# Cross attention, per-token self-attention and a quantised feed-forward block with residuals

A Trainium2 kernel in raw Bass, and a series of changes to it. Each change is traced through the code, then its result is given.

The kernel handles tokens in tiles of 128 rows, alternating between two buffer halves `p`, with the first and last two tiles unrolled around a `Fori`. In the attention block `sp` loads keys and stores results, `pe` transposes, scores and multiplies, `act` empties PSUM banks and takes exponentials, `dve` does statistics, softmax and residuals, and `pool` computes normalisation factors and the self-attention products. The 16 chunks of `Wq` pass through staging slots borrowed from buffers that are idle at that time; `sum_heads` reduces each chunk over its heads into `wqkv`, which `project` reads. Order between engines within a block comes from counted semaphores, such as `w_loaded` and `w_summed` for the staging and `factors1_ready`, `pv_filled` and `qkv_done` for the tiles. A second block then applies the quantised feed-forward weights and finishes the last self-attention tiles.

## The inputs

The reference program's inputs, by name, type and shape:

~~~text
x: float32 [64, 32, 2048]
ctx_4096: float32 [64, 257, 2048]
L0_attn_Wq: float32 [2048, 64, 32]
L0_attn_bq: float32 [64, 32]
L0_attn_Wk: float32 [2048, 64, 1]
L0_attn_bk: float32 [64, 1]
L0_attn_Wv: float32 [2048, 64, 1]
L0_attn_bv: float32 [64, 1]
L0_ffn_weight_q3: int32 [131072, 32]
L0_ffn_weight_ranges: float16 [131072, 2]
L0_ffn_bias: float16 [2048]
~~~

## The kernel

This version passes the check below. Parts that the changes do not touch are left out, as marked.

~~~python
from contextlib import ExitStack
import concourse.bass as bass
from concourse import mybir
F32 = mybir.dt.float32
F16 = mybir.dt.float16
BF16 = mybir.dt.bfloat16
I32 = mybir.dt.int32
NS = 4
LEVELS = 7.0
ALU = mybir.AluOpType
ACT = mybir.ActivationFunctionType
AX = mybir.AxisListType
P = 128
EPS = 1e-5
LO = 2048.0
class Shared:
    def __init__(self, xa, x2, last, row_slots, xb, w_low_last, prod, w_high_last, keysT, w_high_2, xn1T, step_of, least_of, rng,
                 qkv, top, den, num, rden, o, q_rows, ranges, rng_loaded, rows_loaded, range_step, ranges_ready,
                 scaled, w_ready):
        self.xa, self.x2 = xa, x2
        self.last, self.row_slots = last, row_slots
        self.xb, self.w_low_last = xb, w_low_last
# ... lines 23 to 29 left out
        self.scaled, self.w_ready = scaled, w_ready
def wait(eng, sem, value):
    if isinstance(value, int) and value <= 0:
        return
    eng.wait_ge(sem, value)
def pass_by(eng, passed):
    eng.sem_inc(passed, 1)
def at(eng, value):
    return value if isinstance(value, int) else eng.snap(value)
def late(i, turns):
    return not isinstance(i, int) or i >= turns
def chain(eng, sem, base):
    state = [0]
    def link(instruction):
        state[0] += 1
        instruction.then_inc(sem, 1)
        eng.wait_ge(sem, base + state[0])
    return link
def build(nc, x, ctx_kv, Wq, bq, Wk, bk, Wv, bv, q3, ranges, bias, out):
    B, Q, D = x.shape
    K = ctx_kv.shape[1]
    DH, H = Wq.shape[1], Wq.shape[2]
    NB = P // Q
    NT = B // NB
    DC = D // P
    KC = K // P
    DB = D // 512
    CPB = 512 // P
    NW = 3 * DH
    GROUP = q3.shape[1]
    G = D // GROUP
# ... lines 61 to 63 left out
    x2_dram = nc.dram_tensor("x2_scratch", (B * Q, D), F32).ap()
    with ExitStack() as ctx:
        def sb(name, shape, dt):
            return ctx.enter_context(nc.sbuf_tensor(name, shape, dt))
        def sem(name):
            return ctx.enter_context(nc.semaphore(name))
# ... lines 70 to 72 left out
        OT = D // P
# ... lines 74 to 109 left out
EARLY_ROWS = 8
def row_slot(t):
    return t % 4 if t < EARLY_ROWS else t % 2
def rows_landed(t):
    return 16 * (t // 4 + 1 if t < EARLY_ROWS else (t - EARLY_ROWS) // 2 + EARLY_ROWS // 4 + 1)
# ... lines 115 to 121 left out
def add_least(nc, pool, w, t, GROUP, G):
    pool.wait_ge(w.scaled, t + 1)
    rows = w.row_slots[row_slot(t)].rearrange("p (g r) -> p g r", r=GROUP)
    nc.gpsimd.tensor_tensor(rows, rows, w.least_of[:, t, :].unsqueeze(2).broadcast_to((P, G, GROUP)),
                            ALU.add).then_inc(w.w_ready, 1)
def norm_factors(nc, pool, link, stats, factors, consts):
    v, y, a, r, nb = (factors[:, n:n + 1] for n in range(5))
    minus_half, eps, three_halves, minus_one = (consts[:, n:n + 1] for n in range(4))
# ... lines 130 to 137 left out
    return nc.gpsimd.tensor_tensor(nb, a, minus_one, ALU.mult)
NORM_LINKS = 8
NORM_CONSTS = (-0.5, EPS, 1.5, -1.0)
CONSTS_READY = 6
def attention(nc, ident, consts, consts_ready, x_tok, ctx_kv, Wq, bq, Wk, bk, Wv, bv, x2_dram, shared,
              NT, NB, Q, D, DC, KC, DB, CPB, DH, H, NW, GROUP, G):
    SCALE = float(DH) ** -0.5
    DS = DH // NS
    K0 = KC * P
    WRING = 4
    XN2_PAIR = 4
    PROJECT_AT = 8
    PV_ORDER = tuple(range(1, DB)) + (0,)
    EXP_AFTER = (1, 3, 5, 7)
    W_EARLY, W_HALF, W_MORE = 2, 4, 8
    with ExitStack() as ctx:
        def sb(name, shape, dt=F32):
            return ctx.enter_context(nc.sbuf_tensor(name, shape, dt))
        def psum(name, shape):
            return ctx.enter_context(nc.psum_tensor(name, shape, F32))
        def sem(name):
            return ctx.enter_context(nc.semaphore(name))
        xa, xb, xn1T, last, prod = shared.xa, shared.xb, shared.xn1T, shared.last, shared.prod
        qkv, top, den, num, rden, o = shared.qkv, shared.top, shared.den, shared.num, shared.rden, shared.o
        keys = sb("keys", [P, DB + 1, NB, KC, 512])
        xn = sb("xn", [P, D])
        xn2T = sb("xn2T", [P, DC, P])
        keysT = shared.keysT.rearrange("p (r b k) -> p r b k", b=NB, k=K0)
        wqkv = sb("wqkv", [P, DC, NW])
        bias_qkv = sb("bias_qkv", [P, NW])
        wstage = ([prod[:, 2 * h:2 * h + 2].rearrange("p s q k -> p (s q k)") for h in range(2)]
                  + [keys[:, 0, 2 * h:2 * h + 2].rearrange("p b c n -> p (b c n)") for h in range(2)])
        junk = sb("junk", [P, D], BF16)
        probs = sb("probs", [P, K0])
        probsT = sb("probsT", [P, KC, P])
        bn1 = sb("bn1", [P, DB, 6])
        bn2 = sb("bn2", [P, DB, 6])
        mv1 = sb("mv1", [P, 2])
        mv2 = sb("mv2", [P, 2])
        nf1 = sb("nf1", [P, 5])
        nf2 = sb("nf2", [P, 5])
# ... lines 179 to 224 left out
        top_step = sem("top_step")
        ext_step = sem("ext_step")
        bn1_step = sem("bn1_step")
        bn2_step = sem("bn2_step")
        rden_step = sem("rden_step")
        bias_step = sem("bias_step")
        outer_step = sem("outer_step")
        norm1_step = sem("norm1_step")
        norm2_step = sem("norm2_step")
        def xn1_use(i):
            return 1 if isinstance(i, int) and i == 0 else i * 10
        def pair_use(i, j):
            if isinstance(i, int) and i == 0:
                return j + 2
            return i * 10 + (j + 1 if j < XN2_PAIR else j + 2)
        def xn2_use(i):
            return i * 10 + (XN2_PAIR + 1) if not isinstance(i, int) or i < NT else i * 10
        def tiles(eng, tile):
            tile(0, 0)
            tile(1, 1)
            with eng.Fori(1, NT // 2 - 1) as j:
                tile(j * 2, 0)
                tile(j * 2 + 1, 1)
            tile(NT - 2, 0)
            tile(NT - 1, 1)
        def landed(i, p):
            return i * 8 + (16 - 8 * p)
        def slot(d, p):
            return DB if d == 0 and p == 1 else d
        def keys_landed(i, p, d):
            return landed(i, p) * NB if d == 0 else (i + 1) * (16 * NB)
        block = ctx.enter_context(nc.Block())
        @block.sync
        def _(sp):
            def load_x(i, p, freed=0):
                row0 = at(sp, i * P)
                wait(sp, residual_ready, freed)
                sp.dma_start(xa[:, p, :], x_tok[bass.ds(row0, P), :]).then_inc(x_loaded[p], 16)
            def load_last(i, p):
                batch = [at(sp, i * NB + b) for b in range(NB)]
                wait(sp, residual_ready, i - 1)
                for b in range(NB):
                    sp.dma_start(last[b * Q:(b + 1) * Q, p, :],
                                 ctx_kv[bass.ds(batch[b], 1), K0, :].broadcast_to((Q, D))
                                 ).then_inc(last_loaded[p], 16)
            def load_block(i, p, d, batch):
                for b in range(NB):
                    sp.dma_start(keys[:, slot(d, p), b],
                                 ctx_kv[bass.ds(batch[b], 1), 0:K0, d * 512:(d + 1) * 512]
                                 .rearrange("a (c p) n -> p (a c) n", p=P)
                                 ).then_inc(keys_loaded[slot(d, p)], 16)
            def load_first(i, p):
                batch = [at(sp, i * NB + b) for b in range(NB)]
                wait(sp, pv_filled, i * DB - DB)
                pass_by(sp, sp_passed)
                load_block(i, p, 0, batch)
            def load_others(i, p):
                batch = [at(sp, i * NB + b) for b in range(NB)]
                for n, d in enumerate(PV_ORDER[:-1]):
                    wait(sp, pv_filled, i * DB + (n + 1 - DB))
                    pass_by(sp, sp_passed)
                    load_block(i, p, d, batch)
            def store_x2(m, p):
                row0 = at(sp, m * P)
                wait(sp, x2_ready, m + 1)
                sp.dma_start(x2_dram[bass.ds(row0, P), :], xb[:, p, :]).then_inc(x2_stored[p], 16)
            load_x(0, 0)
            load_first(0, 0)
# ... lines 293 to 296 left out
            load_first(1, 1)
            def tile(i, p):
                if late(i, 2):
                    store_x2(i - 2, p)
                if not isinstance(i, int) or i + 1 < NT:
                    load_others(i + 1, 1 - p)
                if not isinstance(i, int) or i + 2 < NT:
                    load_x(i + 2, p, freed=i + 1)
                    load_last(i + 2, p)
                    if isinstance(i, int) and i == 0:
                        sp.wait_ge(w_summed, DC)
                    load_first(i + 2, p)
            tiles(sp, tile)
            sp.wait_ge(residual_ready, NT - 1)
            sp.dma_start(shared.rng, shared.ranges).then_inc(shared.rng_loaded, 16)
            sp.dma_start(last[:, 0, :].bitcast(I32), shared.q_rows[0]).then_inc(shared.rows_loaded[0], 16)
            sp.wait_ge(residual_ready, NT)
            sp.dma_start(last[:, 1, :].bitcast(I32), shared.q_rows[1]).then_inc(shared.rows_loaded[1], 16)
            sp.wait_ge(chunk_scored, NT * DC)
            for t in (2, 3):
                sp.dma_start(shared.row_slots[t].bitcast(I32), shared.q_rows[t]).then_inc(shared.rows_loaded[t], 16)
# ... lines 318 to 320 left out
        def _(pe):
            def turn(n, s, blocks):
                wait(pe, bank_emptied[s], n - 1)
                for j, block_in in enumerate(blocks):
                    mm = nc.tensor.transpose(bank[s][:, j * P:(j + 1) * P], block_in, ident[:])
                mm.then_inc(bank_full[s], 1)
            def turn_tokens(n, source):
                for u in range(4):
                    turn(n, u, [source[:, (4 * u + j) * P:(4 * u + j + 1) * P] for j in range(4)])
            def turn_chunk(i, p, c):
                block_slot = slot(c // CPB, p)
                if c % CPB == 0:
                    pe.wait_ge(keys_loaded[block_slot], keys_landed(i, p, c // CPB))
                for h in range(2):
                    turn(pair_use(i, c // 2), 2 * (c % 2) + h,
                         [keys[:, block_slot, 2 * h + b, kc, (c % CPB) * P:(c % CPB + 1) * P]
                          for b in range(2) for kc in range(KC)])
            def score_chunk(i, c):
                if c == 0:
                    wait(pe, probsT_read, i)
                if c % 4 == 0:
                    pe.wait_ge(bank_emptied[c // 4], xn1_use(i))
                for h in range(2):
                    pe.wait_ge(bank_emptied[2 * (c % 2) + h], pair_use(i, c // 2))
                for b in range(NB):
                    mm = nc.tensor.matmul(scores[b * Q:(b + 1) * Q, 0:K0], xn1T[:, c, b * Q:(b + 1) * Q],
                                          keysT[:, c % 4, b, :], start=(c == 0), stop=(c == DC - 1))
                mm.then_inc(chunk_scored, 1)
            def project(i):
                wait(pe, qkv_read, i - 1)
                for u in range(4):
                    pe.wait_ge(bank_emptied[u], xn2_use(i))
                for c in range(DC):
                    mm = nc.tensor.matmul(qkv_sums[:, 0:NW], xn2T[:, c, :], wqkv[:, c, :],
                                          start=(c == 0), stop=(c == DC - 1))
                mm.then_inc(qkv_done, 1)
            def turn_xn1(i):
                pe.wait_ge(xn1_ready, i + 1)
                turn_tokens(xn1_use(i), xn)
            def turn_ahead(i, p):
                turn_xn1(i)
                turn_chunk(i, p, 0)
                turn_chunk(i, p, 1)
            def tile(i, p):
                for c in range(DC):
                    if c + 2 < DC:
                        turn_chunk(i, p, c + 2)
                    if c + 2 == 2 * XN2_PAIR - 1 and late(i, 1):
                        pe.wait_ge(xn2_ready, i)
                        turn_tokens(xn2_use(i), xn)
                    if c == PROJECT_AT and late(i, 2):
                        project(i)
                    score_chunk(i, c)
                second = isinstance(i, int) and i == 1
                if second:
                    turn_xn1(2)
                elif not isinstance(i, int) or i + 1 < NT:
                    turn_ahead(i + 1, 1 - p)
                pe.wait_ge(probs_ready, (i + 1) * 2)
                for kc in range(KC):
                    mm = nc.tensor.transpose(scores[:, kc * P:(kc + 1) * P], probs[:, kc * P:(kc + 1) * P],
                                             ident[:])
                mm.then_inc(probsT_done, 1)
                pe.wait_ge(probsT_read, i + 1)
                for n, d in enumerate(PV_ORDER):
                    wait(pe, pv_emptied, i * DB + (n - 1))
                    for kc in range(KC):
                        for b in range(NB):
                            mm = nc.tensor.matmul(pvb[n % 2][b * Q:(b + 1) * Q, :],
                                                  probsT[:, kc, b * Q:(b + 1) * Q],
                                                  keys[:, slot(d, p), b, kc, :],
                                                  start=(kc == 0), stop=(kc == KC - 1))
                    mm.then_inc(pv_filled, 1)
                if second:
                    pe.wait_ge(w_summed, DC)
                    pe.wait_ge(wkv_loaded, 32)
                    project(1)
                    turn_chunk(2, 0, 0)
                    turn_chunk(2, 0, 1)
            pe.wait_ge(consts_ready, CONSTS_READY)
            turn_ahead(0, 0)
            tiles(pe, tile)
            pe.wait_ge(xn2_ready, NT)
            turn_tokens(xn2_use(NT), xn)
            project(NT)
        @block.scalar
        def _(act):
            def empty(n, s, target):
                act.wait_ge(bank_full[s], n)
                nc.scalar.copy(target, bank[s][:]).then_inc(bank_emptied[s], 1)
            def empty_tokens(n, target):
                for u in range(4):
                    empty(n, u, target[:, 4 * u:4 * u + 4, :].rearrange("p c n -> p (c n)"))
            def exp_slice(m, s):
                act.wait_ge(prod_ready, m * NS + (s + 1))
                nc.scalar.activation(prod[:, s], prod[:, s], ACT.Exp, scale=SCALE).then_inc(exp_ready, 1)
            def empty_chunk(i, c):
                wait(act, chunk_scored, i * DC + (c - 3))
                for h in range(2):
                    empty(pair_use(i, c // 2), 2 * (c % 2) + h,
                          keysT[:, c % 4, 2 * h:2 * h + 2, :].rearrange("p b k -> p (b k)"))
            def tile(i, p):
                for c in range(DC):
                    if c >= 2:
                        empty_chunk(i, c)
                    if c == 2 * XN2_PAIR - 1 and late(i, 1):
                        empty_tokens(xn2_use(i), xn2T)
                    if c in EXP_AFTER and late(i, 2):
                        exp_slice(i - 2, EXP_AFTER.index(c))
                act.wait_ge(negmax_ready, i + 1)
                wait(act, probsT_done, i)
                nc.scalar.activation(probs[:], scores[:, 0:K0], ACT.Exp, bias=row[:, 1:2],
                                     accum_out=row[:, 2:3]).then_inc(probs_ready, 1)
                nc.scalar.activation(row[:, 3:4], s_last[:, p:p + 1], ACT.Exp, bias=row[:, 1:2]).then_inc(probs_ready, 1)
                if not isinstance(i, int) or i + 1 < NT:
                    empty_tokens(xn1_use(i + 1), xn1T)
                act.wait_ge(probsT_done, i + 1)
                nc.scalar.copy(probsT[:].rearrange("p c n -> p (c n)"), scores[:, 0:K0]).then_inc(probsT_read, 1)
                if not isinstance(i, int) or i + 1 < NT:
                    empty_chunk(i + 1, 0)
                    empty_chunk(i + 1, 1)
# ... lines 442 to 449 left out
        def _(dve):
            def stats1(i, p):
                dve.wait_ge(x_loaded[p], landed(i, p))
                wait(dve, factors1_ready, i)
                for d in range(DB):
                    nc.vector.bn_stats(bn1[:, d], xa[:, p, d * 512:(d + 1) * 512]).then_inc(bn1_step, 1)
                dve.wait_ge(bn1_step, (i + 1) * DB)
                pass_by(dve, dve_passed)
                nc.vector.bn_aggr(mv1[:], bn1[:].rearrange("p d s -> p (d s)")).then_inc(stats1_ready, 1)
            def normalise(i, factors_ready, xn_ready, target, source, factors):
                dve.wait_ge(factors_ready, i + 1)
                nc.vector.tensor_scalar(target, source, factors[:, 3:4], factors[:, 4:5], ALU.mult,
                                        ALU.add).then_inc(xn_ready, 1)
            def qkv_out(i, p):
                q, k = qkv[:, p, 0:DH], qkv[:, p, DH:2 * DH]
                dve.wait_ge(qkv_done, i)
                nc.vector.tensor_tensor(qkv[:, p], qkv_sums[:, 0:NW], bias_qkv[:], ALU.add).then_inc(qkv_read, 1)
                dve.wait_ge(qkv_read, i)
                nc.vector.tensor_reduce(kext[:, 0:1], k, AX.X, ALU.max).then_inc(ext_step, 1)
                nc.vector.tensor_reduce(kext[:, 1:2], k, AX.X, ALU.min).then_inc(ext_step, 1)
                dve.wait_ge(ext_step, i * 2)
                nc.vector.tensor_scalar(qlow[:], q, kext[:, 1:2], None, ALU.mult).then_inc(top_step, 1)
                dve.wait_ge(top_step, i)
                nc.vector.scalar_tensor_tensor(top[:, p], q, kext[:, 0:1], qlow[:],
                                               ALU.mult, ALU.max).then_inc(top_ready, 1)
            def sum_probs(m, s):
                dve.wait_ge(exp_ready, m * NS + (s + 1))
                nc.vector.tensor_reduce(den[:, s * DS:(s + 1) * DS], prod[:, s], AX.X,
                                        ALU.add).then_inc(den_ready, 1)
            def sum_weighted(m, s):
                dve.wait_ge(weighted_ready, m * NS + (s + 1))
                nc.vector.tensor_reduce(num[:, s * DS:(s + 1) * DS], prod[:, s], AX.X,
                                        ALU.add).then_inc(num_ready, 1)
            def finish_self(m):
                dve.wait_ge(den_ready, m * NS + NS)
                nc.vector.reciprocal(rden[:], den[:]).then_inc(rden_step, 1)
                dve.wait_ge(rden_step, m + 1)
                dve.wait_ge(num_ready, m * NS + NS)
                nc.vector.tensor_tensor(o[:], num[:], rden[:], ALU.mult).then_inc(o_ready, 1)
            def sum_heads(c):
                dve.wait_ge(w_loaded[c % WRING], 16 * (c // WRING + 1))
                nc.vector.tensor_reduce(wqkv[:, c, 0:DH],
                                        wstage[c % WRING].rearrange("p (d h) -> p d h", h=H),
                                        AX.X, ALU.add).then_inc(w_summed, 1)
            def score_last(i, p):
                dve.wait_ge(last_loaded[p], i * (8 * NB) + (16 - 8 * p) * NB)
                dve.wait_ge(xn1_ready, i + 1)
                nc.vector.tensor_tensor_reduce(out=junk[:], in0=xn[:], in1=last[:, p, :], scale=1.0,
                                               scalar=0.0, op0=ALU.mult, op1=ALU.add,
                                               accum_out=s_last[:, p:p + 1]).then_inc(last_scored, 1)
            def tile(i, p):
                link = chain(dve, softmax_step, i * 4)
# ... lines 502 to 517 left out
                if late(i, 2):
                    qkv_out(i, 1 - p)
                if more:
                    dve.wait_ge(bank_full[3], xn2_use(i) if late(i, 1) else xn1_use(i))
                    dve.wait_ge(last_scored, i + 1)
                    normalise(i + 1, factors1_ready, xn1_ready, xn[:], xa[:, 1 - p, :], nf1)
                    if late(i, 1):
                        score_last(i + 1, 1 - p)
                if isinstance(i, int) and i == 1:
                    for c in range(W_EARLY, W_HALF):
                        sum_heads(c)
                dve.wait_ge(chunk_scored, (i + 1) * DC)
                wait(dve, probs_ready, i * 2)
                link(nc.vector.tensor_reduce(row[:, 0:1], scores[:, 0:K0], AX.X, ALU.max))
                dve.wait_ge(last_scored, i + 1)
                nc.vector.tensor_scalar(row[:, 1:2], row[:, 0:1], s_last[:, p:p + 1], -1.0, ALU.max,
                                        ALU.mult).then_inc(negmax_ready, 1)
                dve.wait_ge(probs_ready, (i + 1) * 2)
                link(nc.vector.tensor_tensor(row[:, 4:5], row[:, 2:3], row[:, 3:4], ALU.add))
                link(nc.vector.reciprocal(row[:, 5:6], row[:, 4:5]))
                link(nc.vector.tensor_tensor(row[:, 6:7], row[:, 3:4], row[:, 5:6], ALU.mult))
                if late(i, 2):
                    dve.wait_ge(x2_stored[p], landed(i - 2, p))
                nc.vector.scalar_tensor_tensor(xb[:, p, :], last[:, p, :], row[:, 6:7], xa[:, p, :], ALU.mult,
                                               ALU.add).then_inc(residual_ready, 1)
                if isinstance(i, int) and i == 1:
                    for c in range(W_HALF, W_MORE):
                        sum_heads(c)
                dve.wait_ge(residual_ready, i + 1)
                wait(dve, factors2_ready, i)
                for n, d in enumerate(PV_ORDER):
                    part = xb[:, p, d * 512:(d + 1) * 512]
                    dve.wait_ge(pv_filled, i * DB + (n + 1))
                    nc.vector.scalar_tensor_tensor(part, pvb[n % 2][:], row[:, 5:6], part, ALU.mult,
                                                   ALU.add).then_inc(pv_emptied, 1)
                    dve.wait_ge(pv_emptied, i * DB + (n + 1))
                    nc.vector.bn_stats(bn2[:, d], part).then_inc(bn2_step, 1)
                dve.wait_ge(bn2_step, (i + 1) * DB)
                pass_by(dve, dve_passed)
                nc.vector.bn_aggr(mv2[:], bn2[:].rearrange("p d s -> p (d s)")).then_inc(stats2_ready, 1)
                if isinstance(i, int) and i == 1:
                    for c in range(W_MORE, DC):
                        sum_heads(c)
                if isinstance(i, int) and i == NT - 1:
                    dve.wait_ge(shared.rng_loaded, 16)
                    nc.vector.tensor_tensor(shared.step_of, shared.rng[:, :, :, 1], shared.rng[:, :, :, 0],
                                            ALU.subtract).then_inc(shared.range_step, 1)
                    nc.vector.tensor_scalar(shared.least_of, shared.rng[:, :, :, 0], LO, None,
                                            ALU.mult).then_inc(shared.ranges_ready, 1)
                    dve.wait_ge(shared.range_step, 1)
                    nc.vector.tensor_scalar(shared.step_of, shared.step_of, LO / LEVELS, None,
                                            ALU.mult).then_inc(shared.ranges_ready, 1)
                if more:
                    dve.wait_ge(bank_full[3], xn1_use(i + 1))
                if isinstance(i, int) and i == 0:
                    score_last(1, 1)
                dve.wait_ge(last_scored, i + 2 if more else NT)
                normalise(i, factors2_ready, xn2_ready, xn[:], xb[:, p, :], nf2)
                if isinstance(i, int) and i == 1:
                    qkv_out(i, 0)
            stats1(0, 0)
            normalise(0, factors1_ready, xn1_ready, xn[:], xa[:, 0, :], nf1)
            score_last(0, 0)
            dve.wait_ge(small_loaded, 48)
            nc.vector.tensor_reduce(bias_qkv[:, 0:DH], xb[:, 0, :].rearrange("p (d h) -> p d h", h=H), AX.X,
                                    ALU.add).then_inc(bias_step, 1)
            dve.wait_ge(bias_step, 1)
            tiles(dve, tile)
            dve.wait_ge(shared.ranges_ready, 2)
# ... lines 587 to 592 left out
        def _(pool):
            def factors(i, step, mv, nf, stats_ready, factors_ready, xn_ready):
                link = chain(pool, step, i * NORM_LINKS)
                pool.wait_ge(stats_ready, i + 1)
                wait(pool, xn_ready, i)
                norm_factors(nc, pool, link, mv, nf, consts).then_inc(factors_ready, 1)
            def product(m, p, s):
                n = m * NS + (s + 1)
                S = prod[:, s]
# ... lines 602 to 607 left out
            def weigh(m, p, s):
                pool.wait_ge(den_ready, m * NS + (s + 1))
                S = prod[:, s]
                nc.gpsimd.tensor_tensor(S, S, qkv[:, p, 2 * DH:3 * DH].unsqueeze(1).broadcast_to((P, DS, DH)),
                                        ALU.mult).then_inc(weighted_ready, 1)
            def products(m, p, slices):
                pool.wait_ge(top_ready, m + 1)
                for s in slices:
                    product(m, p, s)
# ... lines 617 to 622 left out
            def tile(i, p):
                for s in range(NS):
                    weigh(i - 2, p, s)
                add_self(i - 2, p)
                if not isinstance(i, int) or i + 1 < NT:
                    factors(i + 1, norm1_step, mv1, nf1, stats1_ready, factors1_ready, xn1_ready)
                products(i - 1, 1 - p, range(NS))
                factors(i, norm2_step, mv2, nf2, stats2_ready, factors2_ready, xn2_ready)
# ... lines 631 to 634 left out
            nc.gpsimd.affine_select(out=ident[:], in_=ident[:], compare_op=ALU.not_equal, fill=1.0, base=0,
                                    pattern=[[-1, P]], channel_multiplier=1).then_inc(consts_ready, 1)
            pool.dma_start(xb[:, 0, :], bq.rearrange("d h -> (d h)").unsqueeze(0).broadcast_to((P, DH * H))
                           ).then_inc(small_loaded, 16)
            pool.dma_start(bias_qkv[:, DH:2 * DH], bk.rearrange("d o -> o d").broadcast_to((P, DH))
                           ).then_inc(small_loaded, 16)
            pool.dma_start(bias_qkv[:, 2 * DH:3 * DH], bv.rearrange("d o -> o d").broadcast_to((P, DH))
                           ).then_inc(small_loaded, 16)
            def load_w(c):
                wait(pool, w_summed, c - WRING + 1)
                if c == 2:
                    pool.wait_ge(pv_filled, DB)
                pool.dma_start(wstage[c % WRING], Wq[c * P:(c + 1) * P].rearrange("p d h -> p (d h)")
                               ).then_inc(w_loaded[c % WRING], 16)
            factors(0, norm1_step, mv1, nf1, stats1_ready, factors1_ready, xn1_ready)
            factors(1, norm1_step, mv1, nf1, stats1_ready, factors1_ready, xn1_ready)
            pool.dma_start(wqkv[:, :, DH:2 * DH], Wk.rearrange("(c p) d o -> p c (d o)", p=P)
                           ).then_inc(wkv_loaded, 16)
            pool.dma_start(wqkv[:, :, 2 * DH:3 * DH], Wv.rearrange("(c p) d o -> p c (d o)", p=P)
                           ).then_inc(wkv_loaded, 16)
            for c in range(2):
                load_w(c)
            factors(0, norm2_step, mv2, nf2, stats2_ready, factors2_ready, xn2_ready)
            for c in range(2, W_HALF):
                load_w(c)
            factors(2, norm1_step, mv1, nf1, stats1_ready, factors1_ready, xn1_ready)
            for c in range(W_HALF, DC):
                load_w(c)
            factors(1, norm2_step, mv2, nf2, stats2_ready, factors2_ready, xn2_ready)
            products(0, 0, range(NS))
            with pool.Fori(1, NT // 2 - 1) as j:
                tile(j * 2, 0)
                tile(j * 2 + 1, 1)
            tile(NT - 2, 0)
            tile(NT - 1, 1)
            add_least(nc, pool, shared, 0, GROUP, G)
            for s in range(NS):
                weigh(NT - 2, 0, s)
def feed_forward(nc, ident, consts, x2_dram, bias, out_tok, shared, NT, D, DC, DB, CPB, DH, H, GROUP, G):
    SCALE = float(DH) ** -0.5
    DS = DH // NS
    SELF_ADDS = (5, 11)
    SELF_PRODUCTS = (5, 6, 7, 8)
    SELF_EXPS = (5, 6, 7, 8)
    SELF_SUMS = {5: (0,), 6: (1,), 7: (2,), 8: (3,), 10: (4, 5), 11: (6, 7)}
    SELF_WEIGHS = {9: (0, 1), 10: (2, 3)}
    SELF_FINISH = 11
    SELF_STORES = (7, 12)
    OT = D // P
    with ExitStack() as ctx:
        def sb(name, shape, dt=F32):
            return ctx.enter_context(nc.sbuf_tensor(name, shape, dt))
        def sem(name):
            return ctx.enter_context(nc.semaphore(name))
# ... lines 689 to 693 left out
        def x2(i, p):
            return shared.x2[:, p, :] if isinstance(i, int) and i < 2 else shared.last[:, p, :]
# ... lines 696 to 703 left out
        bank = [ctx.enter_context(nc.psum_tensor(f"turned{n}", [P, 512], F32)) for n in range(4)]
        y = [ctx.enter_context(nc.psum_tensor(f"y{n}", [P, 512], F32)) for n in range(DB)]
# ... lines 706 to 734 left out
        TPB = CPB
        def tiles(eng, tile):
            with eng.Fori(1, NT // 2 - 1) as j:
                tile(j * 2, 0)
                tile(j * 2 + 1, 1)
            tile(NT - 2, 0)
            tile(NT - 1, 1)
        def more(i):
            return not isinstance(i, int) or i + 1 < NT
        def landed(i, p):
            return i * 8 + (16 - 8 * p)
        def rows_use(t):
            return t + 1 if t < TPB else t + 3
        def rows_beside(d, p):
            t = TPB * (d + 1) + 2 * p
            if d == DB - 1:
                return (), ()
            if d == 0:
                return ((t - 1,), (t, t + 1)) if p == 1 else ((), (t,))
            return (t,), (t + 1,)
        def token_use(i):
            return TPB + 1 + i if isinstance(i, int) and i < 2 else i + (OT + 1)
        block = ctx.enter_context(nc.Block())
        @block.sync
        def _(sp):
            def load_x2(i, p, freed=None):
                row0 = at(sp, i * P)
                if freed is not None:
                    sp.wait_ge(*freed)
                sp.dma_start(x2(i, p), x2_dram[bass.ds(row0, P), :]).then_inc(x2_loaded[p], 16)
            def store(i, p, count):
                row0 = at(sp, i * P)
                sp.wait_ge(y_emptied, count)
                sp.dma_start(out_tok[bass.ds(row0, P), :], x2(i, p)).then_inc(out_stored[p], 16)
            def load_rows(t):
                sp.wait_ge(turned_full[3], rows_use(t - (4 if t < EARLY_ROWS + 2 else 2)))
                sp.dma_start(row_slots[row_slot(t)].bitcast(I32), shared.q_rows[t]
                             ).then_inc(shared.rows_loaded[row_slot(t)], 16)
            def store_self(m, p):
                sp.wait_ge(self_added, p + 1)
                sp.dma_start(x2_dram[m * P:(m + 1) * P, :], xb[:, p, :]).then_inc(self_stored, 16)
            load_x2(0, 0)
            load_x2(1, 1)
# ... lines 778 to 787 left out
            def tile(i, p):
                if more(i):
                    load_x2(i + 1, 1 - p, freed=(out_stored[1 - p], landed(i - 1, 1 - p)))
                store(i, p, (i + 1) * DB)
# ... lines 792 to 794 left out
        @block.tensor
        def _(pe):
            def turn(n, s, blocks):
                wait(pe, turned_emptied[s], n - 1)
                for j, block_in in enumerate(blocks):
                    mm = nc.tensor.transpose(bank[s][:, j * P:(j + 1) * P], block_in, ident[:])
                mm.then_inc(turned_full[s], 1)
            def turn_tokens(i):
                pe.wait_ge(xn3_ready, i + 1)
                for u in range(4):
                    turn(token_use(i), u, [xn3[:, (4 * u + j) * P:(4 * u + j + 1) * P] for j in range(4)])
            def turn_rows(t):
                pe.wait_ge(shared.w_ready, t + 1)
                for u in range(4):
                    turn(rows_use(t), u, [row_slots[row_slot(t)][:, (4 * u + j) * P:(4 * u + j + 1) * P] for j in range(4)])
            def product(p, d, bank_of, filled, halfway=()):
                wait(pe, y_emptied, filled - (DB - 1))
                for c in range(DC):
                    if c == DC // 2:
# ... lines 814 to 825 left out
            for d in range(DB):
                for u in range(4):
                    pe.wait_ge(turned_emptied[u], rows_use(TPB * (d + 1) - 1))
                for p in range(2):
                    pe.wait_ge(small_ready, p + 1)
                    product(p, d, (2 * d + p) % DB, 2 * d + p, halfway=rows_beside(d, p)[0])
                    if p == 0 and d in (0, DB - 1):
# ... lines 833 to 835 left out
            def tile(i, p):
                pe.wait_ge(small_ready, i + 1)
                for d in range(DB):
                    if d == 2 and more(i):
                        turn_tokens(i + 1)
                    product(p, d, d, i * DB + d)
            tiles(pe, tile)
        @block.scalar
        def _(act):
            def token_high(i, p):
                for u in range(4):
                    act.wait_ge(turned_full[u], token_use(i))
                    nc.scalar.copy(x_high[:, p, 4 * u:4 * u + 4, :].rearrange("p c n -> p (c n)"),
                                   bank[u][:]).then_inc(high_ready, 1)
            def rows_high(t):
                if t == OT - TPB:
                    act.wait_ge(self_totals, NS)
                for u in range(4):
                    act.wait_ge(turned_full[u], rows_use(t))
# ... lines 855 to 861 left out
            for t in range(TPB, OT):
                rows_high(t)
                if t in SELF_EXPS:
                    s = SELF_EXPS.index(t)
                    act.wait_ge(self_products, s + 1)
                    nc.scalar.activation(prod[:, s], prod[:, s], ACT.Exp, scale=SCALE).then_inc(self_exps, 1)
            token_high(2, 0)
            def tile(i, p):
                if more(i):
                    token_high(i + 1, 1 - p)
            tiles(act, tile)
        @block.vector
        def _(dve):
            def stats(i, p):
                dve.wait_ge(x2_loaded[p], landed(i, p))
                wait(dve, factors3_ready, i)
                for d in range(DB):
                    nc.vector.bn_stats(bn3[:, d], x2(i, p)[:, d * 512:(d + 1) * 512]).then_inc(bn3_step, 1)
# ... lines 880 to 882 left out
            def normalise(i, p):
                dve.wait_ge(factors3_ready, i + 1)
                if late(i, 1):
                    dve.wait_ge(turned_full[3], token_use(i - 1) if isinstance(i, int) else i + OT)
                nc.vector.tensor_scalar(xn3[:], x2(i, p), nf3[:, 3:4], nf3[:, 4:5], ALU.mult,
                                        ALU.add).then_inc(xn3_ready, 1)
            def token_low(i, p):
                for u in range(4):
                    dve.wait_ge(high_ready, 4 * (token_use(i) - 1) + u + 1 if isinstance(i, int)
                                else i * 4 + (4 * OT + u + 1))
                    part = slice(4 * u, 4 * u + 4)
# ... lines 894 to 907 left out
            def add_residual(i, p, d, bank_of, filled):
                dve.wait_ge(y_filled, filled)
                part = x2(i, p)[:, d * 512:(d + 1) * 512]
                nc.vector.tensor_tensor(part, y[bank_of][:], part, ALU.add).then_inc(y_emptied, 1)
# ... lines 912 to 923 left out
            def sum_weighted_before(s):
                nc.vector.tensor_reduce(num[:, s * DS:(s + 1) * DS], prod[:, s], AX.X,
                                        ALU.add).then_inc(before_totals, 1)
            def finish_before():
                nc.vector.reciprocal(rden[:], den[:]).then_inc(before_rden, 1)
                dve.wait_ge(before_rden, 1)
                dve.wait_ge(before_totals, NS)
                nc.vector.tensor_tensor(o[:], num[:], rden[:], ALU.mult).then_inc(before_ready, 1)
            def finish_self():
                dve.wait_ge(before_ready, 1)
                dve.wait_ge(self_summed, NS)
                nc.vector.reciprocal(rden[:], den[:]).then_inc(self_rden, 1)
                dve.wait_ge(self_rden, 1)
                dve.wait_ge(self_totals, NS)
                dve.wait_ge(self_added, 1)
                nc.vector.tensor_tensor(o[:], num[:], rden[:], ALU.mult).then_inc(self_ready, 1)
# ... lines 940 to 974 left out
            def tile(i, p):
                if more(i):
                    stats(i + 1, 1 - p)
                    normalise(i + 1, 1 - p)
                dve.wait_ge(biased, i + 1)
                for d in range(DB):
                    if d == 2 and more(i):
                        token_low(i + 1, 1 - p)
                    add_residual(i, p, d, d, i * DB + (d + 1))
            tiles(dve, tile)
        @block.gpsimd
        def _(pool):
            def factors(i):
                link = chain(pool, norm3_step, i * NORM_LINKS)
                pool.wait_ge(stats3_ready, i + 1)
                wait(pool, xn3_ready, i)
                norm_factors(nc, pool, link, mv3, nf3, consts).then_inc(factors3_ready, 1)
            def add_bias(i, p):
                pool.wait_ge(xn3_ready, i + 1)
                nc.gpsimd.tensor_tensor(x2(i, p), x2(i, p), bias_row[:], ALU.add).then_inc(biased, 1)
            def add_self(p):
                rows = xb[:, p, :].rearrange("p (d h) -> p d h", h=H)
                nc.gpsimd.tensor_tensor(rows, rows, o[:].unsqueeze(2).broadcast_to((P, DH, H)),
                                        ALU.add).then_inc(self_added, 1)
            def product(s):
                S = prod[:, s]
# ... lines 1001 to 1006 left out
            def weigh(s):
                pool.wait_ge(self_summed, s + 1)
                S = prod[:, s]
                nc.gpsimd.tensor_tensor(S, S, qkv[:, 1, 2 * DH:3 * DH].unsqueeze(1).broadcast_to((P, DS, DH)),
                                        ALU.mult).then_inc(self_weighted, 1)
# ... lines 1012 to 1035 left out
            def tile(i, p):
                if more(i):
                    factors(i + 1)
                    add_bias(i + 1, 1 - p)
            tiles(pool, tile)
_INS = ["x", "ctx_4096", "L0_attn_Wq", "L0_attn_bq", "L0_attn_Wk", "L0_attn_bk", "L0_attn_Wv", "L0_attn_bv",
        "L0_ffn_weight_q3", "L0_ffn_weight_ranges", "L0_ffn_bias"]
def kernel(**inputs):
# ... lines 1044 to 1048 left out
    for name in _INS:
        a = np.ascontiguousarray(inputs[name])
        arrays[name] = a
        args.append(nc.dram_tensor(name, a.shape, mybir.dt.from_np(a.dtype), kind="ExternalInput").ap())
    shape = arrays["x"].shape
    out = nc.dram_tensor("out", shape, F32, kind="ExternalOutput").ap()
# ... lines 1055 to 1057 left out
~~~

## The check

Each version is built for the chip and then run in the instruction-level simulator with its race detector on. The run must end, and the outputs must be finite and agree with the reference within bounds. A version can fail by a data race (a PSUM bank conflict among them), a semaphore race, a deadlock, NaN or inf, wrong values, a read of memory that it has not written, or a refusal by the build. The simulator fills memory that was never written with NaN and refuses most reads of bytes that still belong to an earlier tile.

## Change 1, to the kernel above

This one passes the check and is taken as given; some later changes start from it.

~~~diff
--- before.py
+++ after.py
@@ -149,7 +149,7 @@
     PROJECT_AT = 8
     PV_ORDER = tuple(range(1, DB)) + (0,)
     EXP_AFTER = (1, 3, 5, 7)
-    W_EARLY, W_HALF, W_MORE = 2, 4, 8
+    W_EARLY, W_HALF = 4, 8
     with ExitStack() as ctx:
         def sb(name, shape, dt=F32):
             return ctx.enter_context(nc.sbuf_tensor(name, shape, dt))
@@ -540,9 +540,6 @@
                     dve.wait_ge(x2_stored[p], landed(i - 2, p))
                 nc.vector.scalar_tensor_tensor(xb[:, p, :], last[:, p, :], row[:, 6:7], xa[:, p, :], ALU.mult,
                                                ALU.add).then_inc(residual_ready, 1)
-                if isinstance(i, int) and i == 1:
-                    for c in range(W_HALF, W_MORE):
-                        sum_heads(c)
                 dve.wait_ge(residual_ready, i + 1)
                 wait(dve, factors2_ready, i)
                 for n, d in enumerate(PV_ORDER):
@@ -556,7 +553,7 @@
                 pass_by(dve, dve_passed)
                 nc.vector.bn_aggr(mv2[:], bn2[:].rearrange("p d s -> p (d s)")).then_inc(stats2_ready, 1)
                 if isinstance(i, int) and i == 1:
-                    for c in range(W_MORE, DC):
+                    for c in range(W_HALF, DC):
                         sum_heads(c)
                 if isinstance(i, int) and i == NT - 1:
                     dve.wait_ge(shared.rng_loaded, 16)
@@ -642,8 +639,6 @@
                            ).then_inc(small_loaded, 16)
             def load_w(c):
                 wait(pool, w_summed, c - WRING + 1)
-                if c == 2:
-                    pool.wait_ge(pv_filled, DB)
                 pool.dma_start(wstage[c % WRING], Wq[c * P:(c + 1) * P].rearrange("p d h -> p (d h)")
                                ).then_inc(w_loaded[c % WRING], 16)
             factors(0, norm1_step, mv1, nf1, stats1_ready, factors1_ready, xn1_ready)
~~~

## Change 2, to the kernel above

~~~diff
--- before.py
+++ after.py
@@ -144,12 +144,12 @@
     SCALE = float(DH) ** -0.5
     DS = DH // NS
     K0 = KC * P
-    WRING = 4
+    WRING, W_LAST = 4, 12
     XN2_PAIR = 4
     PROJECT_AT = 8
     PV_ORDER = tuple(range(1, DB)) + (0,)
     EXP_AFTER = (1, 3, 5, 7)
-    W_EARLY, W_HALF, W_MORE = 2, 4, 8
+    W_EARLY, W_HALF, W_MORE = 2, 4, 6
     with ExitStack() as ctx:
         def sb(name, shape, dt=F32):
             return ctx.enter_context(nc.sbuf_tensor(name, shape, dt))
@@ -231,6 +231,10 @@
         outer_step = sem("outer_step")
         norm1_step = sem("norm1_step")
         norm2_step = sem("norm2_step")
+        def w_slot(c):
+            return c % WRING if c < W_LAST else c % 2
+        def w_landed(c):
+            return 16 * (c // WRING + 1 if c < W_LAST else W_LAST // WRING + (c - W_LAST) // 2 + 1)
         def xn1_use(i):
             return 1 if isinstance(i, int) and i == 0 else i * 10
         def pair_use(i, j):
@@ -304,7 +308,7 @@
                     load_x(i + 2, p, freed=i + 1)
                     load_last(i + 2, p)
                     if isinstance(i, int) and i == 0:
-                        sp.wait_ge(w_summed, DC)
+                        sp.wait_ge(w_summed, W_LAST)
                     load_first(i + 2, p)
             tiles(sp, tile)
             sp.wait_ge(residual_ready, NT - 1)
@@ -487,9 +491,9 @@
                 dve.wait_ge(num_ready, m * NS + NS)
                 nc.vector.tensor_tensor(o[:], num[:], rden[:], ALU.mult).then_inc(o_ready, 1)
             def sum_heads(c):
-                dve.wait_ge(w_loaded[c % WRING], 16 * (c // WRING + 1))
+                dve.wait_ge(w_loaded[w_slot(c)], w_landed(c))
                 nc.vector.tensor_reduce(wqkv[:, c, 0:DH],
-                                        wstage[c % WRING].rearrange("p (d h) -> p d h", h=H),
+                                        wstage[w_slot(c)].rearrange("p (d h) -> p d h", h=H),
                                         AX.X, ALU.add).then_inc(w_summed, 1)
             def score_last(i, p):
                 dve.wait_ge(last_loaded[p], i * (8 * NB) + (16 - 8 * p) * NB)
@@ -641,11 +645,11 @@
             pool.dma_start(bias_qkv[:, 2 * DH:3 * DH], bv.rearrange("d o -> o d").broadcast_to((P, DH))
                            ).then_inc(small_loaded, 16)
             def load_w(c):
-                wait(pool, w_summed, c - WRING + 1)
+                wait(pool, w_summed, c - (WRING if c < W_LAST + 2 else 2) + 1)
                 if c == 2:
                     pool.wait_ge(pv_filled, DB)
-                pool.dma_start(wstage[c % WRING], Wq[c * P:(c + 1) * P].rearrange("p d h -> p (d h)")
-                               ).then_inc(w_loaded[c % WRING], 16)
+                pool.dma_start(wstage[w_slot(c)], Wq[c * P:(c + 1) * P].rearrange("p d h -> p (d h)")
+                               ).then_inc(w_loaded[w_slot(c)], 16)
             factors(0, norm1_step, mv1, nf1, stats1_ready, factors1_ready, xn1_ready)
             factors(1, norm1_step, mv1, nf1, stats1_ready, factors1_ready, xn1_ready)
             pool.dma_start(wqkv[:, :, DH:2 * DH], Wk.rearrange("(c p) d o -> p c (d o)", p=P)
~~~

The change stages chunks from `W_LAST` on in the two `prod` slots only, lets `sp` load `keys` after `W_LAST` sums, and lowers `W_MORE` to 6. Two things are to be checked: whether no staged chunk in `keys[:, 0]` is still unread when `w_summed` reaches `W_LAST`, and whether `w_slot`, `w_landed` and the wait in `load_w` agree on each slot's previous chunk and load count.

For c < 12 `w_slot(c)` is c % 4, and slots 2 and 3 are the halves of `keys[:, 0]`. They hold chunks 2, 3, 6, 7, 10 and 11. Chunks 12 to 15 take c % 2, which is `prod`. `w_summed` counts sums in chunk order, so 12 means that chunks 0 to 11 have landed and been read. `load_first(2, 0)`, behind `sp.wait_ge(w_summed, W_LAST)`, overwrites nothing that is still needed.

Loads 12 and 13 wait for 9 and 10, which cover chunks 8 and 9, the previous ones in slots 0 and 1. Loads 14 and 15 wait for 13 and 14, which cover chunks 12 and 13. `w_landed` gives slot 0 the values 16, 32, 48, 64 and 80 for chunks 0, 4, 8, 12 and 14; slot 1 has the same values for 1, 5, 9, 13 and 15.

Loads 2 and 3, ahead of `factors(2, ...)`, still need no sum. With `W_MORE` at 6, chunks 6 to 15 are summed after `bn_aggr(mv2...)`, and `pe` asks for 16 sums only behind its `pv_filled` matmuls, so no circle forms.

Verdict: it passes the check.

Result: the version passed the check.

## Change 3, on top of change 1

~~~diff
--- before.py
+++ after.py
@@ -144,12 +144,12 @@
     SCALE = float(DH) ** -0.5
     DS = DH // NS
     K0 = KC * P
-    WRING = 4
+    WRING = 3
     XN2_PAIR = 4
     PROJECT_AT = 8
     PV_ORDER = tuple(range(1, DB)) + (0,)
     EXP_AFTER = (1, 3, 5, 7)
-    W_EARLY, W_HALF = 4, 8
+    W_EARLY, W_HALF = 3, 6
     with ExitStack() as ctx:
         def sb(name, shape, dt=F32):
             return ctx.enter_context(nc.sbuf_tensor(name, shape, dt))
@@ -165,8 +165,8 @@
         keysT = shared.keysT.rearrange("p (r b k) -> p r b k", b=NB, k=K0)
         wqkv = sb("wqkv", [P, DC, NW])
         bias_qkv = sb("bias_qkv", [P, NW])
-        wstage = ([prod[:, 2 * h:2 * h + 2].rearrange("p s q k -> p (s q k)") for h in range(2)]
-                  + [keys[:, 0, 2 * h:2 * h + 2].rearrange("p b c n -> p (b c n)") for h in range(2)])
+        wstage = [xb[:, 1, :]] + [prod[:, 2 * h:2 * h + 2].rearrange("p s q k -> p (s q k)")
+                                         for h in range(2)]
         junk = sb("junk", [P, D], BF16)
         probs = sb("probs", [P, K0])
         probsT = sb("probsT", [P, KC, P])
@@ -304,7 +304,7 @@
                     load_x(i + 2, p, freed=i + 1)
                     load_last(i + 2, p)
                     if isinstance(i, int) and i == 0:
-                        sp.wait_ge(w_summed, DC)
+                        sp.wait_ge(w_summed, DC - WRING)
                     load_first(i + 2, p)
             tiles(sp, tile)
             sp.wait_ge(residual_ready, NT - 1)
@@ -647,10 +647,10 @@
                            ).then_inc(wkv_loaded, 16)
             pool.dma_start(wqkv[:, :, 2 * DH:3 * DH], Wv.rearrange("(c p) d o -> p c (d o)", p=P)
                            ).then_inc(wkv_loaded, 16)
-            for c in range(2):
+            for c in range(WRING):
                 load_w(c)
             factors(0, norm2_step, mv2, nf2, stats2_ready, factors2_ready, xn2_ready)
-            for c in range(2, W_HALF):
+            for c in range(W_EARLY, W_HALF):
                 load_w(c)
             factors(2, norm1_step, mv1, nf1, stats1_ready, factors1_ready, xn1_ready)
             for c in range(W_HALF, DC):
~~~

The change cuts the `Wq` staging ring to three slots, in `xb[:, 1, :]` and `prod`, regroups loads and sums in threes, and lowers the `w_summed` count for which `sp` waits. Two things are to be checked: whether the lowered count covers every buffer that `load_first(2, 0)` overwrites, and whether chunks staged in `xb[:, 1, :]` are kept apart from the second tile's use of that buffer.

`load_first(2, 0)` writes `keys[:, 0]`. The new `wstage` holds no part of `keys`, and the call's own wait for `pv_filled` at 2 * DB - DB = 4 places it after the first tile's reads. A count of `DC - WRING` = 13 leaves nothing uncovered there.

Slot 0 is now `xb[:, 1, :]`, for chunks 0, 3, 6 and on; chunk 6 is the third load and brings `w_loaded[0]` to 48. `load_w(6)` waits for `w_summed` at 4, which `sum_heads(3)` supplies in `range(W_EARLY, W_HALF)`, before the second tile's softmax. `sum_heads(6)` belongs to `range(W_HALF, DC)`, after `bn_aggr(mv2...)`.

Between the two, `dve` writes the residual into `xb[:, p, :]` with p = 1. Its highest wait on `w_loaded[0]` so far is 32, in `sum_heads(3)`. Nothing orders that write against the DMA of chunk 6 into the same bytes: a data race.

A second fault lies later: chunks 9, 12 and 15 overwrite `xb[:, 1, :]` before `normalise(1, ...)` reads it. They need `sum_heads(6)` first, so the residual write meets the race earlier.

Verdict: it fails with a data race.

Result: the version failed with a data race.

~~~text
RaceCondition: Single-core race (core 0)
WRITE(xb) without proper synchronization with prior op WRITE(xb) that updates w_loaded0 to 48, but this WRITE only waited on w_loaded0 >= 32. The prior op is SDMA packets on SWDGE queue 0 (qPoolDynamic) engines 0,1,2,3,4,5,6,7,8,9,10,11,12,13,14,15 (#11 on engine 0).
Prior Instruction I-4325 :  PL DMACopy wait:S[w_summed]>=4 out=[dt.float32@xb_set+2048:[[4096, 128], [1, 2048]]] in=[dt.float32@L0_attn_Wq_set+1572864:[[2048, 128], [1, 2048]]] queue=qPoolDynamic mode=Copy oob_is_err=True cce_op=AluOpType.bypass single_packet=False ant_dge_precooked=False  update:S[w_loaded0]+=16
[cut]
~~~

## Change 4, to the kernel above

~~~diff
--- before.py
+++ after.py
@@ -149,7 +149,7 @@
     PROJECT_AT = 8
     PV_ORDER = tuple(range(1, DB)) + (0,)
     EXP_AFTER = (1, 3, 5, 7)
-    W_EARLY, W_HALF, W_MORE = 2, 4, 8
+    W_EARLY, W_HALF, W_MORE = 2, 5, 8
     with ExitStack() as ctx:
         def sb(name, shape, dt=F32):
             return ctx.enter_context(nc.sbuf_tensor(name, shape, dt))
~~~

The change raises `W_HALF` from 4 to 5, so one more chunk of `Wq` is loaded before `factors(2, ...)` and summed before the second tile's softmax. Two things are to be checked: whether `load_w(4)` gets its `w_summed` count from sums that run before the wait for `factors1_ready`, and whether the loops split at `W_HALF` still load and sum each chunk exactly once, in order.

`load_w(c)` waits for `w_summed` at c - 3. The loop `range(2, W_HALF)` now issues loads 2, 3 and 4 ahead of `factors(2, norm1_step, ...)`; the first two need no sum and load 4 needs one. Slot reuse relies on `w_summed` counting in chunk order, so chunks 0 and 1 are summed ahead of `range(W_EARLY, W_HALF)`. Between `normalise(i + 1, factors1_ready, ...)` and that group only `score_last` stands, so the two early sums lie in front of the wait for `factors1_ready`. They need only loads 0 and 1, which `pool` issued long before. The count of 1 is reached, load 4 goes out and `factors(2, ...)` follows.

The loads run over `range(2)`, `range(2, 5)` and `range(5, 16)`, each chunk once. The sums behind the early pair run over 2 to 4, 5 to 7 and 8 to 15. `sum_heads(4)` waits for `w_loaded[0]` at 32, from a load already issued before `factors(2, ...)`. `project(1)` still waits for all 16.

Verdict: it passes the check.

Result: the version passed the check.

## Change 5, on top of change 1

~~~diff
--- before.py
+++ after.py
@@ -639,6 +639,8 @@
                            ).then_inc(small_loaded, 16)
             def load_w(c):
                 wait(pool, w_summed, c - WRING + 1)
+                if c == 2:
+                    pool.wait_ge(pv_filled, DB)
                 pool.dma_start(wstage[c % WRING], Wq[c * P:(c + 1) * P].rearrange("p d h -> p (d h)")
                                ).then_inc(w_loaded[c % WRING], 16)
             factors(0, norm1_step, mv1, nf1, stats1_ready, factors1_ready, xn1_ready)
@@ -647,10 +649,10 @@
                            ).then_inc(wkv_loaded, 16)
             pool.dma_start(wqkv[:, :, 2 * DH:3 * DH], Wv.rearrange("(c p) d o -> p c (d o)", p=P)
                            ).then_inc(wkv_loaded, 16)
-            for c in range(2):
+            for c in range(WRING):
                 load_w(c)
             factors(0, norm2_step, mv2, nf2, stats2_ready, factors2_ready, xn2_ready)
-            for c in range(2, W_HALF):
+            for c in range(W_EARLY, W_HALF):
                 load_w(c)
             factors(2, norm1_step, mv1, nf1, stats1_ready, factors1_ready, xn1_ready)
             for c in range(W_HALF, DC):
~~~

The change restores the `pv_filled` wait in `load_w` and issues all four first loads of `Wq` before `factors(0, norm2_step, ...)`. Two things are to be checked: whether `pv_filled` can reach `DB` without the factors that `pool` computes after that wait, and whether the DMAs into `keys[:, 0]` for chunks 2 and 3 both follow the first tile's last read of that block.

`pv_filled` gets four increments in the first tile, one per block of `PV_ORDER`. In the version it starts from, `pool` issues loads 0 and 1 and then stops in `factors(0, norm2_step, ...)` for `stats2_ready` at 1. `dve` adds that in `bn_aggr(mv2...)`, after its loop has waited for `pv_filled` up to 4. Here `pool` stops at the same point of its stream, for a count that this `stats2_ready` already presupposes. In the first tile `dve` asks for `factors2_ready` only in `normalise(0, ...)`, after the aggregate, since `wait` skips a count of 0. The four increments need no later factor.

`PV_ORDER` ends with 0, and `slot(0, 0)` is 0, so the matmuls on `keys[:, 0]` come last and carry the fourth increment. Matmuls complete in program order, as the Trainium skill's page "TensorE: Matmul & The Clock Gate" states, so 4 covers every read. `load_w(2)` stands behind that wait and `load_w(3)` behind `load_w(2)` on the same stream.

Loads 4 to 7 ahead of `factors(2, ...)` wait for 1 to 4 sums, which the four early ones supply.

Verdict: it passes the check.

Result: the version passed the check.

## Change 6, to the kernel above

~~~diff
--- before.py
+++ after.py
@@ -149,7 +149,7 @@
     PROJECT_AT = 8
     PV_ORDER = tuple(range(1, DB)) + (0,)
     EXP_AFTER = (1, 3, 5, 7)
-    W_EARLY, W_HALF, W_MORE = 2, 4, 8
+    W_EARLY, W_HALF, W_MORE = 2, 7, 9
     with ExitStack() as ctx:
         def sb(name, shape, dt=F32):
             return ctx.enter_context(nc.sbuf_tensor(name, shape, dt))
~~~

The change raises `W_HALF` from 4 to 7 and `W_MORE` from 8 to 9, moving the boundaries of the groups in which `Wq` is loaded and summed. Two things are to be checked: whether all `w_summed` counts awaited ahead of `factors(2, ...)` are reached before `dve` waits for `factors1_ready` from it, and whether the regrouped sums are complete before `project(1)` reads `wqkv`.

`load_w(c)` waits for `w_summed` at c - 3. The loop `range(2, W_HALF)` now issues loads 2 to 6 ahead of `factors(2, norm1_step, ...)`, and loads 4, 5 and 6 wait for 1, 2 and 3. With `W_EARLY` at 2, the third sum is `sum_heads(2)`, the first of `range(W_EARLY, W_HALF)` in the second tile of `dve`. It stands behind `normalise(i + 1, factors1_ready, ...)`, which with i = 1 waits for `factors1_ready` at 3. Each `factors` call adds one; the calls for 0 and 1 give 2.

The sums over 2 to 6, 7 to 8 and 9 to 15 would complete the 16 that `pe` awaits before `project(1)`, so that place would hold if it were reached.

It is not reached. `pool` stands at `load_w(6)` with `w_summed` at 2 and needs 3. `dve` stands at `normalise(2, ...)` with `factors1_ready` at 2 and needs 3. `factors(2, ...)` is behind the load, and `sum_heads(2)` is behind the normalise. `pe`, `act` and `sp` wait for later `dve` counts, so the machine stops.

Verdict: it deadlocks.

Result: the version deadlocked.

~~~text
DeadlockException: Deadlock detected!
simulate(): machine quiescent with 6 timeline(s) still parked — deadlock:
  Core 0: DVE waits for PL, PL waits for DVE.
  The program has branches, so an instruction said to be still to come may never run.
  Core 0: DVE is stuck at I-3684 (TensorScalarPtr, kernel.py:461): factors1_ready (Sem143) is 2 and must be >= 3. PL I-4325 (TensorTensor, kernel.py:138) would add 1, but comes 10 instructions after I-4306, where PL is stuck; 3 more instructions would add to it.
  Core 0: PL is stuck at I-4306 (DMACopy, kernel.py:647): w_summed (Sem125) is 2 and must be >= 3. DVE I-3689 (TensorReduce, kernel.py:491) would add 1, but comes 4 instructions after I-3684, where DVE is stuck; 13 more instructions would add to it.
[cut]
~~~

## Change 7, on top of change 1

~~~diff
--- before.py
+++ after.py
@@ -149,7 +149,7 @@
     PROJECT_AT = 8
     PV_ORDER = tuple(range(1, DB)) + (0,)
     EXP_AFTER = (1, 3, 5, 7)
-    W_EARLY, W_HALF = 4, 8
+    W_EARLY, W_HALF = 3, 6
     with ExitStack() as ctx:
         def sb(name, shape, dt=F32):
             return ctx.enter_context(nc.sbuf_tensor(name, shape, dt))
@@ -639,6 +639,8 @@
                            ).then_inc(small_loaded, 16)
             def load_w(c):
                 wait(pool, w_summed, c - WRING + 1)
+                if c == 2:
+                    pool.wait_ge(pv_filled, DB)
                 pool.dma_start(wstage[c % WRING], Wq[c * P:(c + 1) * P].rearrange("p d h -> p (d h)")
                                ).then_inc(w_loaded[c % WRING], 16)
             factors(0, norm1_step, mv1, nf1, stats1_ready, factors1_ready, xn1_ready)
~~~

The change lowers `W_EARLY` to 3 and `W_HALF` to 6 and restores the `pv_filled` wait before the load of chunk 2. Two things are to be checked: whether the three early sums supply every `w_summed` count that `load_w` needs ahead of `factors(2, ...)`, and whether the restored wait on `pv_filled` is met by work that needs nothing `pool` issues after it.

Ahead of `factors(2, norm1_step, ...)` stand loads 0 to 5. With `WRING` 4, loads 0 to 3 need no sum, load 4 needs `w_summed` at 1 and load 5 at 2. `w_summed` counts in chunk order, and `range(W_EARLY, W_HALF)` starts at chunk 3 right behind `normalise(2, ...)` and `score_last`, so three sums stand ahead of the `factors1_ready` wait. They use loads 0 to 2, which need no sum. Three covers both counts. Loads 6 to 9 then need 3 to 6, which sums 3 to 5 complete; load 10 and later ones wait for sums after `bn_aggr(mv2...)`.

The wait `pool.wait_ge(pv_filled, DB)` comes behind `factors(0, norm2_step, ...)`, which waits for `stats2_ready` at 1. `dve` adds that only after its loop over `PV_ORDER` has waited for `pv_filled` at 4. The restored wait therefore finds its count already reached and adds no dependence. In the version it starts from, load 2 also follows `factors(0, ...)`, so the early sum of chunk 2 gets its data on the same condition.

Verdict: it passes the check.

Result: the version passed the check.
